# A change to a kernel

A Trainium2 kernel in Tile. Each change is traced through the code before it is run; then its result is given, and at the end why.

## The inputs

The reference program's inputs, by name, type and shape:

~~~text
L0_attn_x: float32 [4, 2048, 512]
L0_attn_input_weights: float32 [512, 512]
L0_attn_xis: float32 [512]
L0_attn_proj_matrix: float32 [512, 512]
L0_ffn_router_w: float32 [512, 64]
L0_ffn_gate_w: float32 [64, 512, 256]
L0_ffn_up_w: float32 [64, 512, 256]
L0_ffn_down_w: float32 [64, 256, 512]
L0_ffn_shared_gate_w: float32 [512, 256]
L0_ffn_shared_up_w: float32 [512, 256]
L0_ffn_shared_down_w: float32 [256, 512]
~~~

## The kernel

This version passes the check below.

~~~python
from contextlib import ExitStack
import concourse.bass as bass
import concourse.tile as tile
from concourse import mybir
from concourse.bass import ts
from concourse.masks import make_identity, make_upper_triangular
from concourse._compat import with_exitstack
FP = mybir.dt.float32
FPR = mybir.dt.float32r
I32 = mybir.dt.int32
AF = mybir.ActivationFunctionType
ALU = mybir.AluOpType
AX = mybir.AxisListType
PSUM = bass.MemoryType.PSUM
DRAM = bass.MemoryType.DRAM
P = 128
T = 8192
H = 512
R = 512
E = 64
I = 256
G = 8
EG = E // G
TG = 4
K = 8
CAP = 256
SCALE = 2.5
EPS = 1e-5
TB = 512
NB = T // TB
NS = TB // P
KC = H // P
RC = R // P
IC = I // P
NH = CAP // P
SLOTS4 = 40
UT = TB // 2
GAP = 5
NCH = T // P
TE = 4
TPAD = T + CAP
XW = H + E + 1
NEG = -1.0e30
TAKEN = -3.0e38
AFTER = mybir.DependencyInfo(mybir.DependencyClass.Sync, mybir.DependencyReason.DATA)
ORDER = mybir.DependencyInfo(mybir.DependencyClass.NoSync, mybir.DependencyReason.DATA)
@with_exitstack
def rfs_attention_moe_kernel(
    ctx: ExitStack,
    tc: tile.TileContext,
    x: bass.AP,
    iw: bass.AP,
    xis: bass.AP,
    proj: bass.AP,
    rw: bass.AP,
    gw: bass.AP,
    uw: bass.AP,
    dw: bass.AP,
    sgw: bass.AP,
    suw: bass.AP,
    sdw: bass.AP,
    out: bass.AP,
):
    nc = tc.nc
    xf = x.flatten_outer_dims()
    const = ctx.enter_context(tc.tile_pool(name="const", bufs=1))
    dram = ctx.enter_context(tc.tile_pool(name="dram", bufs=1, space=DRAM))
    ps_tr = ctx.enter_context(tc.tile_pool(name="ps_tr", bufs=2, space=PSUM))
    ps_mm = ctx.enter_context(tc.tile_pool(name="ps_mm", bufs=4, space=PSUM))
    ps_sm = ctx.enter_context(tc.tile_pool(name="ps_sm", bufs=2, space=PSUM))
    four = ctx.enter_context(tc.tile_pool(name="four", bufs=SLOTS4))
    rows = ctx.enter_context(tc.tile_pool(name="rows", bufs=4))
    rt = ctx.enter_context(tc.tile_pool(name="rt", bufs=1))
    act = ctx.enter_context(tc.tile_pool(name="act", bufs=4))
    def kib4(shape, name, dt=FPR):
        return four.tile(shape, dt, tag="four", name=name)
    xnw = dram.tile([TPAD, XW], FP, name="xnw")
    turned = dram.tile([NB // 2, 2, P, KC, TB], FP, name="turned")
    attn = dram.tile([NB // 2 * TB, H], FP, name="attn")
    upto = dram.tile([NCH * E, P], FP, name="upto")
    norms = dram.tile([NB + 1, TB], FP, name="norms")
    def upper(dst, src):
        return nc.scalar.copy(dst, src)
    def rest(dst, src, hi, on=nc.vector):
        return on.tensor_tensor(dst, src, hi.bitcast(FP), ALU.subtract)
    def products(ps, w, v, start, stop):
        n = len(w)
        for part, (a, b) in enumerate(((0, 0), (0, 1), (1, 0))):
            for c in range(n):
                last["pe"] = nc.tensor.matmul(
                    ps,
                    w[c][a],
                    v[c][b],
                    start=(start and part == 0 and c == 0),
                    stop=(stop and part == 2 and c == n - 1),
                )
        return last["pe"]
    def behind(a, b):
        tc.add_manual_dep(a.ins, b.ins.name, ORDER, reason="what a needs comes late")
    def in_turn(*group):
        for a in group:
            for b in last.get("pool", ()):
                behind(a, b)
        last["pool"] = group
    class Chunks:
        def __init__(self, n, name, dt=FPR, cols=TB):
            self.per = 1024 // cols
            self.t = [kib4([P, self.per, cols], name, dt) for _ in range(n // self.per)]
        def __getitem__(self, c):
            return self.t[c // self.per][:, c % self.per, :]
    def parts(pair, n, cols=slice(None)):
        hi, lo = pair
        return [(hi[c][:, cols], lo[c][:, cols]) for c in range(n)]
    def load_rows(src, name, at_once=2):
        xb = Chunks(NS, name, FP)
        for k, t in enumerate(xb.t):
            for s in range(0, 2, at_once):
                r0 = (2 * k + s) * P
                nc.sync.dma_start(
                    t[:, s : s + at_once, :],
                    src[r0 : r0 + at_once * P, :].rearrange("(s p) d -> p s d", p=P),
                )
        return xb
    def load_tokens(b):
        return load_rows(xf[ts(b, TB), :], "xb")
    def store_rows(b, k, xb):
        r0 = b * TB + k * UT
        return nc.sync.dma_start(
            out[r0 : r0 + UT, :].rearrange("(s p) d -> p s d", p=P), xb.t[k]
        )
    last = {}
    late_blocks = range(1, NB - 1, 2)
    last_stored = late_blocks[-1]
    wi = load_rows(iw, "wi", 1)
    ab = const.tile([P, RC], FP, name="ab")
    nc.sync.dma_start(ab, xis.rearrange("(c p) -> p c", p=P))
    pj = load_rows(proj, "pj")
    xbs = {0: load_tokens(0)}
    rw_sb = kib4([P, KC, E], "rw_sb", FP)
    nc.sync.dma_start(rw_sb, rw.rearrange("(c p) e -> p c e", p=P))
    def load_shared_gates():
        sgu = [kib4([P, KC, I], "sgu", FP) for _ in range(2)]
        for t, w in zip(sgu, (sgw, suw)):
            nc.sync.dma_start(t, w.rearrange("(c p) i -> p c i", p=P))
        return sgu
    def load_shared_down():
        sd = kib4([P, IC, H], "sd", FP)
        nc.sync.dma_start(sd, sdw.rearrange("(c p) h -> p c h", p=P))
        return sd
    xbs[1] = load_tokens(1)
    sgu = load_shared_gates()
    sd = load_shared_down()
    ident = const.tile([P, P], FP, name="ident")
    make_identity(nc, ident)
    ident_r = const.tile([P, P], FPR, name="ident_r")
    nc.gpsimd.tensor_copy(ident_r, ident)
    tri = kib4([P, P], "tri", FP)
    make_upper_triangular(nc, tri, 1.0, diag=True)
    tri_r = const.tile([P, P], FPR, name="tri_r")
    nc.gpsimd.tensor_copy(tri_r, tri)
    ones_r = const.tile([P, P], FPR, name="ones_r")
    nc.gpsimd.memset(tri, 1.0)
    nc.gpsimd.tensor_copy(ones_r, tri)
    earlier = const.tile([P, G, G], FP, name="earlier")
    nc.vector.memset(earlier, 1.0)
    nc.gpsimd.affine_select(
        out=earlier,
        in_=earlier,
        pattern=[[1, G], [-1, G]],
        compare_op=ALU.is_gt,
        fill=0.0,
        base=0,
        channel_multiplier=0,
    )
    slot_i = rt.tile([P, NH], I32, tag="we", name="slot_i", bufs=4)
    nc.gpsimd.iota(slot_i, pattern=[[P, NH]], base=0, channel_multiplier=1)
    slot = const.tile([P, NH], FP, name="slot")
    nc.gpsimd.tensor_copy(slot, slot_i)
    erow_i = kib4([P, E], "erow_i", I32)
    nc.gpsimd.iota(erow_i, pattern=[[1, E]], base=-E, channel_multiplier=0)
    erow = const.tile([P, E], FP, name="erow")
    nc.gpsimd.tensor_copy(erow, erow_i)
    taken = const.tile([P, E], FP, name="taken")
    nc.vector.memset(taken, 0.0)
    begun = [const.tile([P, NS, E], FP, name=f"begun{h}") for h in range(NH)]
    for t in begun:
        nc.gpsimd.memset(t, 0.0)
    zrow = rows.tile([P, XW], FP, tag="xw", name="zrow")
    nc.gpsimd.memset(zrow, 0.0)
    nc.gpsimd.memset(zrow[:, XW - 1 :], 1.0)
    for n in range(NH):
        nc.sync.dma_start(xnw[T + n * P : T + n * P + P, :], zrow)
    for n in range(NH):
        nc.sync.dma_start(out[T + n * P : T + n * P + P, :], zrow[:, :H])
    def inverse_root(y, v, on):
        a = rt.tile([P, NS], FP, tag="a", name="a", bufs=2)
        yi = y.bitcast(I32)
        nc.vector.tensor_scalar(yi, v.bitcast(I32), 1, None, ALU.logical_shift_right)
        last["seed"] = nc.vector.tensor_scalar(
            yi, yi, -1.0, float(0x5F3759DF), ALU.mult, ALU.add
        )
        for _ in range(3):
            on.tensor_tensor(a, y, v, ALU.mult)
            on.tensor_tensor(a, a, y, ALU.mult)
            on.tensor_scalar(a, a, -0.5, 1.5, ALU.mult, ALU.add)
            on.tensor_tensor(y, a, y, ALU.mult)
    SQ = 32
    padded = [const.tile([P, SQ], FP, name=f"padded{n}") for n in range(3)]
    for t in padded:
        nc.gpsimd.memset(t, 0.0)
    def as_row(n, cols):
        sq = rt.tile([P, SQ], FP, tag="sq", name="sq32", bufs=2)
        behind(nc.vector.transpose(sq, cols), last["rest"])
        row = norms[n].rearrange("(s k i) -> k s i", s=NS, i=SQ)
        for k in range(P // SQ):
            nc.sync.dma_start(row[k], sq[k * SQ : k * SQ + NS, :])
    def across(n):
        q = rt.tile([P, TB], FP, tag="q", name="q", bufs=3)
        nc.sync.dma_start(q, norms[n].partition_broadcast(P))
        return q
    def statistics(rows_of, after=NS * [None]):
        mv = rt.tile([P, NS, 2], FP, tag="mv", name="mv", bufs=2)
        for s in range(NS):
            st = rt.tile([P, 6], FP, tag="st", name="st", bufs=4)
            last["stats"] = nc.vector.bn_stats(st, rows_of[s])
            if after[s] is not None:
                behind(last["stats"], after[s])
            nc.vector.bn_aggr(mv[:, s, :], st)
        return mv
    def roots(b, mv, on=nc.gpsimd):
        ve = rt.tile([P, NS], FP, tag="ve", name="ve", bufs=2)
        nc.vector.tensor_scalar(ve, mv[:, :, 1], EPS, None, ALU.add)
        rstd = rt.tile([P, NS], FP, tag="rstd", name="rstd", bufs=2)
        inverse_root(rstd, ve, on)
        shift = rt.tile([P, NS], FP, tag="shift", name="shift", bufs=2)
        on.tensor_tensor(shift, mv[:, :, 0], rstd, ALU.mult)
        last["shift"] = on.tensor_scalar(shift, shift, -1.0, None, ALU.mult)
        q1 = rt.tile([P, NS], FP, tag="q1", name="q1", bufs=2)
        nc.gpsimd.tensor_tensor(q1, mv[:, :, 1], rstd, ALU.mult)
        nc.gpsimd.tensor_tensor(q1, q1, rstd, ALU.mult)
        nc.gpsimd.tensor_scalar(padded[b % 2][:, :NS], q1, -0.5 * H, None, ALU.mult)
        return rstd, shift
    def normalize(b, rstd, shift):
        xb = xbs[b]
        xw = [rows.tile([P, NH, XW], FP, tag="xw", name="xw") for _ in range(NS // NH)]
        for s in range(NS):
            normed_s = nc.scalar.activation(
                xw[s // NH][:, s % NH, :H],
                xb[s],
                AF.Identity,
                bias=shift[:, s : s + 1],
                scale=rstd[:, s : s + 1],
            )
            behind(normed_s, last["upper"])
        if b % 2:
            for k in range(TB // UT):
                store_rows(b, k, xb)
            del xbs[b]
        return xw
    def turn(src, name, pools=((ps_tr, "tr"),), after=None):
        hi = Chunks(KC, name + "_h")
        lo = Chunks(KC, name + "_l")
        for kc in range(KC):
            pool, tag = pools[kc % len(pools)]
            ps = pool.tile([P, TB], FP, tag=tag, name="ps_x")
            for s in range(NS):
                last["turn"] = nc.tensor.transpose(ps[:, ts(s, P)], src(s)[:, ts(kc, P)], ident)
                if after is not None:
                    behind(last["turn"], after)
                    after = None
            last["upper"] = upper(hi[kc], ps)
            last["rest"] = rest(lo[kc], ps, hi[kc])
        return hi, lo
    xTs = {}
    def look_up(b):
        xw = normed.pop(b)
        xT = turn(
            lambda s: xw[s // NH][:, s % NH, :],
            "xT",
            ((ps_tr, "tr"), (ps_sm, "sm")) if b else ((ps_mm, "mm"),),
            last["pe"],
        )
        if b % 2:
            for n, part in enumerate(xT):
                for k, t in enumerate(part.t):
                    nc.sync.dma_start(turned[b // 2, n, :, 2 * k : 2 * k + 2, :], t.bitcast(FP))
        yield
        pl = ps_sm.tile([P, TB], FP, tag="sm", name="ps_l")
        for n, v in enumerate(xT):
            for kc in range(KC):
                logits = nc.tensor.matmul(
                    pl,
                    rwp[:, kc].rearrange("p t e -> p (t e)"),
                    v[kc],
                    start=(n == 0 and kc == 0),
                    stop=(n == 1 and kc == KC - 1),
                )
                if n == 0 and kc == 0:
                    behind(logits, last["pe"])
        lt = act.tile([P, TB], FP, tag="t", name="lt")
        nc.scalar.copy(lt, pl)
        as_row(b, padded[b % 2])
        if b % 2 == 0:
            xTs[b] = xT
        yield
        pt = ps_sm.tile([P, NS, 2, E], FP, tag="sm", name="ps_lt")
        for s in range(NS):
            back = nc.tensor.transpose(
                pt[:, s].rearrange("p t e -> p (t e)"), lt[:, ts(s, P)], ident
            )
            if s == 0:
                behind(back, last["pe"])
        four_t = kib4([P, 4, NS, E], "lt4", FP)
        lg, lr, gt_t, eq_t = (four_t[:, k] for k in range(4))
        nc.scalar.copy(lr, pt[:, :, 1, :])
        nc.vector.tensor_tensor(lg, pt[:, :, 0, :], lr, ALU.add)
        for k, t in enumerate(xw):
            nc.scalar.activation(
                t[:, :, H : H + E], lg[:, k * NH : k * NH + NH, :], AF.Exp, scale=-1.0
            )
        yield
        gm = rt.tile([P, NS, G], FP, tag="gm", name="gm")
        nc.vector.tensor_reduce(
            gm, lg.rearrange("p s (g e) -> p s g e", e=EG), AX.X, ALU.max
        )
        other = gm.unsqueeze(2).to_broadcast([P, NS, G, G])
        own = gm.unsqueeze(3).to_broadcast([P, NS, G, G])
        gt, eq = (t.rearrange("p s (g h) -> p s g h", h=G) for t in (gt_t, eq_t))
        nc.vector.tensor_tensor(gt, other, own, ALU.is_gt)
        nc.vector.tensor_tensor(eq, other, own, ALU.is_equal)
        nc.vector.tensor_tensor(
            eq, eq, earlier.unsqueeze(1).to_broadcast([P, NS, G, G]), ALU.mult
        )
        nc.vector.tensor_tensor(gt, gt, eq, ALU.add)
        rank = rt.tile([P, NS, G], FP, tag="rank", name="rank")
        nc.vector.tensor_reduce(rank, gt, AX.X, ALU.add)
        pen = rt.tile([P, NS, G], FP, tag="pen", name="pen")
        nc.vector.tensor_scalar(pen, rank, float(TG), NEG, ALU.is_ge, ALU.mult)
        ml = lr
        nc.vector.tensor_tensor(
            ml.rearrange("p s (g e) -> p s g e", e=EG),
            lg.rearrange("p s (g e) -> p s g e", e=EG),
            pen.unsqueeze(3).to_broadcast([P, NS, G, EG]),
            ALU.add,
        )
        yield
        mr = gt_t
        top = rt.tile([P, NS, K], FP, tag="top", name="top", bufs=2)
        for s in range(NS):
            nc.vector.max(top[:, s, :], ml[:, s, :])
            nc.vector.match_replace(mr[:, s, :], top[:, s, :], ml[:, s, :], TAKEN)
        mask_r = rt.tile([P, NS, E], FPR, tag="mask", name="mask_r")
        nc.vector.tensor_scalar(mask_r, mr, TAKEN * 0.9, None, ALU.is_le)
        mask = mask_r.bitcast(FP)
        prior_r = rt.tile([P, NS, E], FPR, tag="prior", name="prior_r")
        prior = prior_r.bitcast(FP)
        nc.vector.tensor_copy(prior_r[:, 0, :], taken)
        for s in range(1, NS):
            nc.vector.tensor_tensor(
                prior_r[:, s, :], prior[:, s - 1, :], mask[:, s - 1, :], ALU.add
            )
        nc.vector.tensor_tensor(taken, prior[:, NS - 1, :], mask[:, NS - 1, :], ALU.add)
        yield
        yield
        pb = ps_sm.tile([P, NS, E], FP, tag="sm", name="ps_b")
        counted = nc.tensor.matmul(
            pb.rearrange("p s e -> p (s e)"),
            ones_r,
            prior_r.rearrange("p s e -> p (s e)"),
            start=True,
            stop=True,
        )
        behind(counted, last["pe"])
        pu = ps_sm.tile([P, NS // 2, P], FP, tag="sm", name="ps_u")
        for q in range(NS // 2):
            for part, (w, v) in enumerate(((mask_r, tri_r), (prior_r, ones_r))):
                nc.tensor.matmul(
                    pu[:, q, :],
                    w[:, 2 * q : 2 * q + 2, :].rearrange("p s e -> p (s e)"),
                    v,
                    start=part == 0,
                    stop=part == 1,
                )
        cu = rt.tile([P, NS // 2, P], FP, tag="cu", name="cu")
        nc.scalar.copy(cu, pu)
        nc.sync.dma_start(upto[ts(b, NS * E), :].rearrange("(q p) t -> p q t", p=P), cu)
        nc.scalar.activation(top, top, AF.Exp, scale=-1.0)
        nc.vector.tensor_scalar(top, top, 1.0, None, ALU.add)
        nc.vector.reciprocal(top, top)
        den = rt.tile([P, NS], FP, tag="den", name="den")
        nc.vector.tensor_reduce(den, top, AX.X, ALU.add)
        for k, t in enumerate(xw):
            nc.vector.tensor_scalar(
                t[:, :, H + E], den[:, k * NH : k * NH + NH], 1e-9, 1.0 / SCALE, ALU.max, ALU.mult
            )
            nc.sync.dma_start(
                xnw[b * TB + k * NH * P : b * TB + (k + 1) * NH * P, :].rearrange(
                    "(s p) d -> p s d", p=P
                ),
                t,
            )
        yield
        for h in range(NH):
            nc.vector.scalar_tensor_tensor(
                begun[h], pb, slot[:, h : h + 1], begun[h], ALU.is_le, ALU.add
            )
    def projected(v, rc, ps):
        products(ps, parts(pT, KC, ts(rc, P)), v, True, True)
    def exponent(dst, nsq, rc, ps):
        return nc.vector.scalar_tensor_tensor(
            dst, nsq, ab[:, rc : rc + 1], ps, ALU.mult, ALU.add
        )
    def gated(dst, g, u):
        nc.scalar.activation(dst, g, AF.Tanh, scale=0.5)
        nc.vector.scalar_tensor_tensor(dst, dst, 1.0, g, ALU.add, ALU.mult)
        nc.vector.scalar_tensor_tensor(dst, dst, 0.5, u, ALU.mult, ALU.mult)
    def feature(fT, v, nsq, rc, ps):
        f = act.tile([P, TB], FP, tag="t", name="f")
        projected(v, rc, ps)
        exponent(f, nsq, rc, ps)
        nc.scalar.activation(f, f, AF.Exp, scale=ab[:, rc : rc + 1])
        upper(fT[0][rc], f)
        last["dve"] = rest(fT[1][rc], f, fT[0][rc])
    def attended(po, fT, s, start):
        return products(po, parts(fT, RC, ts(s, P)), parts(fW, RC), start, True)
    def dense(b, xT, whole, w, rows_of):
        (sgu_h, sgu_l), (sd_h, sd_l) = w
        nsq = across(b) if whole else None
        hT = [kib4([P, IC, TB], "hT") for _ in range(2)]
        v = parts(xT, KC)
        for ic in range(IC):
            gu = []
            for n in range(2):
                ps = ps_mm.tile([P, TB], FP, tag="mm", name="ps_gu")
                wn = [(sgu_h[n][:, c, ts(ic, P)], sgu_l[n][:, c, ts(ic, P)]) for c in range(KC)]
                products(ps, wn, v, True, True)
                gu.append(ps)
            g, u = gu
            r = act.tile([P, TB], FP, tag="t", name="r")
            gated(r, g, u)
            upper(hT[0][:, ic, :], r)
            last["dve"] = rest(hT[1][:, ic, :], r, hT[0][:, ic, :])
            yield
        sds = [(sd_h[:, c, :], sd_l[:, c, :]) for c in range(IC)]
        xb, y = rows_of()
        done = []
        def shared(s, stop):
            po = ps_mm.tile([P, H], FP, tag="mm", name="ps_o")
            wn = [(hT[0][:, c, ts(s, P)], hT[1][:, c, ts(s, P)]) for c in range(IC)]
            products(po, wn, sds, True, stop)
            return po
        def finish(s, po):
            if y is not None:
                nc.vector.tensor_tensor(xb[s], xb[s], y[s], ALU.add)
            last["dve"] = nc.vector.tensor_tensor(xb[s], po, xb[s], ALU.add)
            done.append(s)
            if b == last_stored:
                r0 = b * TB + s * P
                nc.sync.dma_start(out[r0 : r0 + P, :], xb[s])
            elif s ^ 1 in done:
                store_rows(b, s // 2, xb)
        if whole:
            fT = Chunks(RC, "fT"), Chunks(RC, "fT")
            for rc in range(RC):
                ps = ps_mm.tile([P, TB], FP, tag="mm", name="ps_f")
                feature(fT, v, nsq, rc, ps)
                yield
        for s in range(NS):
            po = shared(s, not whole)
            if whole:
                attended(po, fT, s, False)
            finish(s, po)
            yield
    def fetch_block(b):
        xT = Chunks(KC, "xT_h"), Chunks(KC, "xT_l")
        for n, part in enumerate(xT):
            for k, t in enumerate(part.t):
                nc.sync.dma_start(t.bitcast(FP), turned[b // 2, n, :, 2 * k : 2 * k + 2, :])
        return xT
    def late_attention(blocks):
        blocks = list(blocks)
        nxt = fetch_block(blocks[0]), across(blocks[0])
        yield
        for n, b in enumerate(blocks):
            xu, nsq = nxt
            fT = Chunks(RC, "fU"), Chunks(RC, "fU")
            for rc in range(RC):
                ps = ps_sm.tile([P, TB], FP, tag="sm", name="ps_fu")
                feature(fT, parts(xu, KC), nsq, rc, ps)
                yield
            if n + 1 < len(blocks):
                nxt = fetch_block(blocks[n + 1]), across(blocks[n + 1])
            for s in range(NS):
                if s % 2 == 0:
                    yb = kib4([P, 2, H], "yb", FP)
                po = ps_sm.tile([P, H], FP, tag="sm", name="ps_y")
                attended(po, fT, s, True)
                last["dve"] = nc.vector.tensor_copy(yb[:, s % 2, :], po)
                if "down" in last:
                    behind(last["dve"], last["down"])
                if s % 2:
                    r0 = (b // 2) * TB + (s // 2) * UT
                    nc.sync.dma_start(
                        attn[r0 : r0 + UT, :].rearrange("(s p) d -> p s d", p=P), yb
                    )
                yield
    added = []
    def chain(group):
        for n, a in enumerate(group):
            for b in group[:n]:
                tc.declare_no_dep(a.ins, b.ins, reason="different rows")
            for b in added[-1] if added else ():
                tc.add_manual_dep(a.ins, b.ins.name, AFTER, reason="rows in common")
        added.append(group)
    wmv = statistics(wi)
    wT = turn(lambda s: wi[s], "wT", ((ps_tr, "tr"), (ps_sm, "sm")))
    wq = const.tile([P, NS], FP, name="wq")
    nc.gpsimd.tensor_tensor(wq, wmv[:, :, 0], wmv[:, :, 0], ALU.mult)
    nc.gpsimd.tensor_tensor(wq, wq, wmv[:, :, 1], ALU.add)
    nc.gpsimd.tensor_scalar(padded[2][:, :NS], wq, -0.5 * H, None, ALU.mult)
    as_row(NB, padded[2])
    wn = across(NB)
    pT = turn(lambda s: pj[s], "pT", ((ps_mm, "mm"),))
    rwp = const.tile([P, KC, 2, E], FPR, name="rwp")
    behind(upper(rwp[:, :, 0, :], rw_sb), last["upper"])
    rest(rwp[:, :, 1, :], rw_sb, rwp[:, :, 0, :], nc.gpsimd)
    normed = {}
    normed[0] = normalize(0, *roots(0, statistics(xbs[0], NS * [last["rest"]]), nc.vector))
    first = last["shift"]
    roots1 = roots(1, statistics(xbs[1], NS * [first]))
    seed1 = last["seed"]
    def split(t, name, after=(None, None)):
        hi, lo = kib4(list(t.shape), name + "_h"), kib4(list(t.shape), name + "_l")
        for a, b in zip((upper(hi, t), rest(lo, t, hi)), after):
            if b is not None:
                behind(a, b)
        return hi, lo
    def split_gates(gu):
        return list(zip(*(split(t, "gu") for t in gu)))
    def split_down(d):
        return split(d, "d")
    sgate = split(sgu[0], "gu", (None, seed1))
    ps_w = []
    for rc in range(RC):
        pool, tag = ((ps_sm, "sm"), (ps_tr, "tr"))[rc // 2]
        ps_w.append(pool.tile([P, H], FP, tag=tag, name="ps_f"))
        projected(parts(wT, KC), rc, ps_w[rc])
    late = look_up(0)
    next(late)
    upper0 = last["upper"]
    sup = split(sgu[1], "gu", (upper0, last["rest"]))
    fw = Chunks(RC, "fw", FP)
    for rc in range(RC):
        exponents = exponent(fw[rc], wn, rc, ps_w[rc])
        behind(exponents, last["rest"])
    normed[1] = normalize(1, *roots1)
    shared_w = list(zip(sgate, sup)), split(sd, "d", (upper0, exponents))
    eab = const.tile([P, RC], FP, name="eab")
    nc.scalar.activation(eab, ab, AF.Exp)
    coef = const.tile([P, RC], FP, name="coef")
    nc.vector.scalar_tensor_tensor(coef, eab, 1.0 / R, eab, ALU.mult, ALU.mult)
    next(late)
    next(late)
    fW = Chunks(RC, "fW_h"), Chunks(RC, "fW_l")
    def features_w(rc):
        f = fw[rc]
        behind(nc.scalar.activation(f, f, AF.Exp, scale=ab[:, rc : rc + 1]), upper0)
        behind(nc.vector.tensor_scalar(f, f, coef[:, rc : rc + 1], None, ALU.mult), first)
        upper(fW[0][rc], f)
        rest(fW[1][rc], f, fW[0][rc])
    line = const.tile([P, E, NH], I32, name="line")
    first_of = const.tile([P, E, NH], FP, name="first_of")
    who = const.tile([P, E, NH], I32, name="who")
    def chunks():
        for h in range(NH):
            j = rt.tile([P, E], FP, tag="j", name="j")
            nc.vector.tensor_reduce(j, begun[h].rearrange("p s e -> p e s"), AX.X, ALU.add)
            nc.vector.scalar_tensor_tensor(line[:, :, h], j, float(E), erow, ALU.mult, ALU.add)
            nc.vector.tensor_scalar(first_of[:, :, h], j, float(P), -float(P), ALU.mult, ALU.add)
    def find(at, e):
        for h in range(NH):
            in_turn(
                nc.gpsimd.indirect_dma_start(
                    out=at[:, e % TE, h, :],
                    out_offset=None,
                    in_=upto,
                    in_offset=bass.IndirectOffsetOnAxis(ap=line[:, e, h : h + 1], axis=0),
                )
            )
    def tokens_of(n, at, after):
        sl = slot.unsqueeze(1).to_broadcast([P, TE, NH])
        less = nc.vector.tensor_tensor(
            at, at, sl.unsqueeze(3).to_broadcast([P, TE, NH, P]), ALU.is_le
        )
        behind(less, after)
        tok = rt.tile([P, TE, NH], FP, tag="tok", name="tok", bufs=2)
        nc.vector.tensor_reduce(tok, at, AX.X, ALU.add)
        nc.vector.tensor_tensor(tok, tok, first_of[:, ts(n, TE), :], ALU.add)
        own = rt.tile([P, TE, NH], FP, tag="sown", name="sown", bufs=2)
        nc.vector.scalar_tensor_tensor(own, tok, float(T), sl, ALU.is_ge, ALU.mult)
        nc.vector.tensor_tensor(who[:, ts(n, TE), :], tok, own, ALU.add)
    def seek():
        chunks()
        ats = {}
        for e in range(E + TE):
            n, k = divmod(e, TE)
            if e < E:
                if k == 0:
                    ats[n] = kib4([P, TE, NH, P], "at", FP)
                find(ats[n], e)
            if k == 1 and n:
                tokens_of(n - 1, ats.pop(n - 1), last["dve"])
            yield
    def load_gates(e):
        gu = [kib4([P, KC, I], "gu", FP) for _ in range(2)]
        for t, w in zip(gu, (gw, uw)):
            nc.sync.dma_start(t, w[e].rearrange("(c p) i -> p c i", p=P))
        return gu
    def load_down(e):
        d = kib4([P, IC, H], "d", FP)
        nc.sync.dma_start(d, dw[e].rearrange("(c p) h -> p c h", p=P))
        return d
    def gather(e):
        xgs[e] = rows.tile([P, NH, XW], FP, tag="xw", name="xg")
        for h in range(NH):
            in_turn(
                nc.gpsimd.indirect_dma_start(
                    out=xgs[e][:, h, :],
                    out_offset=None,
                    in_=xnw,
                    in_offset=bass.IndirectOffsetOnAxis(ap=who[:, e, h : h + 1], axis=0),
                )
            )
    def turn_slots(e):
        xg = xgs.pop(e)
        xr = xg.bitcast(FPR)
        gp = [kib4([P, KC, CAP], "gT") for _ in range(2)]
        for c2 in range(KC // 2):
            pr = ps_tr.tile([P, 2, CAP], FPR, tag="tr", name="ps_t")
            ps = pr.bitcast(FP)
            for c in range(2):
                for h in range(NH):
                    turned_s = nc.tensor.transpose(
                        pr[:, c, ts(h, P)], xr[:, h, ts(c2 * 2 + c, P)], ident_r
                    )
                    if e == 0:
                        behind(turned_s, last["pe"])
            cs = slice(2 * c2, 2 * c2 + 2)
            upper(gp[0][:, cs, :], ps)
            turned_r = rest(gp[1][:, cs, :], ps, gp[0][:, cs, :])
        we = rt.tile([P, NH], FP, tag="we", name="we", bufs=4)
        shares = nc.vector.scalar_tensor_tensor(
            we, xg[:, :, H + e], 1.0, xg[:, :, H + E], ALU.add, ALU.mult
        )
        behind(shares, turned_r)
        nc.vector.reciprocal(we, we)
        wes[e] = we
        return gp
    def hidden(e, gp, w):
        hi, lo = w
        v = [(gp[0][:, c, :], gp[1][:, c, :]) for c in range(KC)]
        gu = []
        for n in range(2):
            ps = ps_mm.tile([P, IC, CAP], FP, tag="mm", name="ps_gu")
            for ic in range(IC):
                wn = [(hi[n][:, c, ts(ic, P)], lo[n][:, c, ts(ic, P)]) for c in range(KC)]
                products(ps[:, ic, :], wn, v, True, True)
            gu.append(ps)
        g, u = gu
        sg = act.tile([P, IC, CAP], FP, tag="t", name="sg")
        gated(sg, g, u)
        hp = kib4([P, 2, IC, CAP], "ehT")
        upper(hp[:, 0], sg)
        last["dve"] = rest(hp[:, 1], sg, hp[:, 0])
        return hp
    def down(e, hp, w):
        dh, dl = w
        group = []
        ye = yes[e % len(yes)]
        for h in range(NH):
            po = ps_mm.tile([P, H], FP, tag="mm", name="ps_e")
            products(
                po,
                [(hp[:, 0, c, ts(h, P)], hp[:, 1, c, ts(h, P)]) for c in range(IC)],
                [(dh[:, c, :], dl[:, c, :]) for c in range(IC)],
                True,
                True,
            )
            nc.scalar.activation(ye[:, h, :], po, AF.Copy, scale=wes[e][:, h : h + 1])
            now = nc.gpsimd.indirect_dma_start(
                out=out,
                out_offset=bass.IndirectOffsetOnAxis(ap=who[:, e, h : h + 1], axis=0),
                in_=ye[:, h, :],
                in_offset=None,
                compute_op=ALU.add,
            )
            group.append(now)
        chain(group)
        in_turn(*group)
    xgs, wes, gps, gates, downs, gws, dws, hps = ({} for _ in range(8))
    slots = seek()
    rest_of = late_attention(late_blocks)
    rest_steps = len(late_blocks) * (RC + NS)
    fronts = {0: late}
    xbs[2] = load_tokens(2)
    step = 0
    def routing(t):
        for b in sorted(fronts):
            if next(fronts[b], fronts) is fronts:
                del fronts[b]
        b, k = divmod(t + GAP, GAP)
        if k == (b == 1) and b < NB:
            fronts[b] = look_up(b)
            next(fronts[b])
        if k == GAP - 3 and b + 1 < NB:
            normed[b + 1] = normalize(b + 1, *roots(b + 1, statistics(xbs[b + 1])))
        if k == 1 and b + 2 < NB:
            xbs[b + 2] = load_tokens(b + 2)
    for b in range(0, NB, 2):
        for n, _ in enumerate(dense(b, xTs.pop(b), True, shared_w, lambda: (xbs.pop(b), None))):
            if b == 0 and n < RC:
                features_w(n)
            routing(step)
            step += 1
            if b == NB - 2:
                if n in (0, 2):
                    gates[n // 2] = load_gates(n // 2)
                if n == 4:
                    downs[0] = load_down(0)
                if n == 3:
                    next(rest_of)
                if n == 8:
                    for k in range(RC):
                        for _ in range(2):
                            next(slots)
                        next(rest_of)
                    for e in range(4):
                        gather(e)
    for n in range(NS):
        next(rest_of)
        if n < 2:
            next(slots)
        if n == 0:
            gws[0] = split_gates(gates.pop(0))
    rest_steps -= RC + NS
    gps[0] = turn_slots(0)
    yes = [kib4([P, NH, H], "ye", FP) for _ in range(3)]
    def ends():
        order = [NB - 1, *late_blocks]
        def one(b, w, xT, y, early):
            def fetch():
                return load_rows(out[ts(b, TB), :], "xo"), y
            got = fetch() if early else None
            whole = b not in late_blocks
            return dense(b, xT, whole, w, lambda: got or fetch()), 2 + whole * RC + NS
        raw, w = (load_shared_gates(), load_shared_down()), []
        cur, left = one(order[0], w, fetch_block(order[0]), None, False)
        yield
        w += [split_gates(raw[0]), split_down(raw[1])]
        yield
        ahead = 0
        for n in range(len(order)):
            nxt = None
            if n + 1 < len(order):
                b = order[n + 1]
                fetched = fetch_block(b), load_rows(attn[ts(b // 2, TB), :], "y")
            for k in range(ahead, left):
                next(cur)
                if k == 2 and n + 1 < len(order):
                    nxt, steps = one(b, w, *fetched, True)
                if nxt is not None and k in (left - 4, left - 2):
                    next(nxt)
                yield
            next(cur, None)
            if nxt is not None:
                cur, left, ahead = nxt, steps, 2
    last_of = ends()
    for i in range(E + 1):
        if i + 2 < E:
            gates[i + 2] = load_gates(i + 2)
        if i + 1 < E:
            downs[i + 1] = load_down(i + 1)
        if i < E:
            hps[i] = hidden(i, gps.pop(i), gws.pop(i))
        next(slots, None)
        if i + 4 < E:
            gather(i + 4)
        if i + 1 < E:
            gps[i + 1] = turn_slots(i + 1)
            gws[i + 1] = split_gates(gates.pop(i + 1))
        for _ in range(rest_steps * i // E, rest_steps * (i + 1) // E):
            next(rest_of, None)
        if i >= E - 2:
            next(last_of)
        if i == E:
            next(last_of)
        if i > 0:
            down(i - 1, hps.pop(i - 1), dws.pop(i - 1))
        if i < E:
            dws[i] = split_down(downs.pop(i))
            if i == E - 2:
                last["down"] = last["rest"]
    for _ in last_of:
        pass
_INS = [
    "L0_attn_x",
    "L0_attn_input_weights",
    "L0_attn_xis",
    "L0_attn_proj_matrix",
    "L0_ffn_router_w",
    "L0_ffn_gate_w",
    "L0_ffn_up_w",
    "L0_ffn_down_w",
    "L0_ffn_shared_gate_w",
    "L0_ffn_shared_up_w",
    "L0_ffn_shared_down_w",
]
def kernel(**inputs):
    import numpy as _np
    import concourse.bacc as _bacc
    import concourse.tile as _tile
    from concourse import mybir as _mybir
    from concourse.bass_utils import run_bass_kernel_spmd as _run
    nc = _bacc.Bacc("TRN2", target_bir_lowering=False, num_devices=1)
    arrays, args = {}, []
    for name in _INS:
        a = _np.ascontiguousarray(inputs[name])
        arrays[f"in_{name}_dram"] = a
        args.append(
            nc.dram_tensor(f"in_{name}_dram", a.shape, _mybir.dt.from_np(a.dtype), kind="ExternalInput").ap()
        )
    args.append(nc.dram_tensor("out_0_dram", (TPAD, H), FP, kind="ExternalOutput").ap())
    with _tile.TileContext(nc) as tc:
        rfs_attention_moe_kernel(tc, *args)
    r = _run(nc, [arrays], core_ids=[0])
    return r.results[0]["out_0_dram"][:T].reshape(inputs["L0_attn_x"].shape)
~~~

## The check

Each version is built for the chip and then run in the instruction-level simulator with its race detector on. The run must end, and the outputs must be finite and agree with the reference within bounds. A version can fail by a data race, a semaphore race, a deadlock, NaN or inf, wrong values, a read of memory that it has not written, or a refusal by the build. The simulator fills memory that was never written with NaN and refuses most reads of bytes that still belong to an earlier tile. Tile gives a tile its slot at its first write; tiles of one tag take their slots in the order in which the code first writes them, while other ready work may be reordered; a deadlock over slots is found when the kernel is built. The race detector takes semaphore waits and drains, with what follows from them, as order. Queue order serves between TensorE's matmuls and transposes, except in the row-tile case below; on another engine it does not order a compute instruction's write after an earlier compute instruction's read, whatever the distance. It also counts as data races, when nothing orders them, two engines on one PSUM bank and 32-partition quadrant, reads included; two matmuls from different row tiles of one tiling mode into one bank and quadrant; and two Pool instructions in which different Q7 cores both read or both write the same 16 partitions, the cores being counted from each operand's start partition. A wait on an engine's compute instruction covers its earlier compute instructions. Most reads of SBUF or PSUM bytes last written under another tensor's name are refused, padding included.

## Change 1, to the kernel above

~~~diff
--- before.py
+++ after.py
@@ -451,7 +451,7 @@
             return po
         def finish(s, po):
             if y is not None:
-                nc.vector.tensor_tensor(xb[s], xb[s], y[s], ALU.add)
+                behind(nc.vector.tensor_tensor(xb[s], xb[s], y[s], ALU.add), last["dve"])
             last["dve"] = nc.vector.tensor_tensor(xb[s], po, xb[s], ALU.add)
             done.append(s)
             if b == last_stored:
@@ -531,7 +531,9 @@
     seed1 = last["seed"]
     def split(t, name, after=(None, None)):
         hi, lo = kib4(list(t.shape), name + "_h"), kib4(list(t.shape), name + "_l")
-        for a, b in zip((upper(hi, t), rest(lo, t, hi)), after):
+        both = upper(hi, t), rest(lo, t, hi)
+        last["split"] = both[1]
+        for a, b in zip(both, after):
             if b is not None:
                 behind(a, b)
         return hi, lo
@@ -764,11 +766,12 @@
             if n + 1 < len(order):
                 b = order[n + 1]
                 fetched = fetch_block(b), load_rows(attn[ts(b // 2, TB), :], "y")
+            whole = n == 0
             for k in range(ahead, left):
                 next(cur)
                 if k == 2 and n + 1 < len(order):
                     nxt, steps = one(b, w, *fetched, True)
-                if nxt is not None and k in (left - 4, left - 2):
+                if nxt is not None and k in (left - 4 - whole, left - 2):
                     next(nxt)
                 yield
             next(cur, None)
@@ -799,7 +802,7 @@
         if i < E:
             dws[i] = split_down(downs.pop(i))
             if i == E - 2:
-                last["down"] = last["rest"]
+                last["down"] = last["split"]
     for _ in last_of:
         pass
 _INS = [
~~~

### Trace

1. The diff, hunk by hunk.
 - `finish`: the add `xb[s] += y[s]` gains an ORDER edge to `last["dve"]`. It touches the "xo" and "y" tiles of pool `four`.
 - `split`: the two calls move into `both`, and `last["split"]` keeps the vector subtract.
 - `ends`: a new local `whole = n == 0`; the first early step of `nxt` moves from `left - 4` to `left - 4 - whole`. It touches tags "four" (hT), "mm" and "t".
 - Main loop: `last["down"]` becomes `last["split"]` in place of `last["rest"]`.

2. `behind(a, b)` makes `a` follow `b`, with NoSync. In `finish` the tensor_tensor is built first, then `last["dve"]` is read, so `b` is older in the code. Every writer of `last["dve"]` is a vector instruction: `rest(...)` with default `on=nc.vector`, `nc.vector.tensor_copy`, `nc.vector.tensor_tensor`. The name exists long before, set by `dense` of block 0. Both ends sit on one engine.

3. Could this edge hide a real dependency that needs a semaphore? `y` is not None only for late blocks. At s=0, `b` is the subtract of some hT; at s=1 it is normally the add into `xb[0]`, or a subtract of the next block's hT. `xb[1]` is the other half of the tile, `t[:, 1, :]`, so no bytes are shared. The following `xb[s] = po + xb[s]` does read the result, but that pair carries no manual edge and Tile tracks it. No order by data is replaced.

4. `split`: is the evaluation order altered? Before, the tuple was built inside `zip` as upper, then rest; `both` builds the same two in the same order. `after` was evaluated by the caller in both forms. `both[1]` is on VectorE, since no `on` is passed. No operand changes.

5. `last["down"]` is set at the end of i=62, after `split_down(downs.pop(62))`, whose `split` call is the latest. The reader is in `late_attention`. `rest_steps` = 7*8 - 8 = 48. At i=62 the range is 46..47 and precedes the assignment; at i=63 it is 47..48, one step; at i=64, 48*65//64 = 48, none. So exactly one instruction is bound: the yb copy for block 13, s=3. It now follows the subtract that writes `d_l` of expert 62.

6. Can that subtract wait for a slot that the copy must free? Live `four` tiles, in code order, at that split: fW 4, pT 4, yes 2, fU 4, yb 1, shared raw 3, block 15's xT 4, gws[63] 4, raw downs[62] and downs[63] 2, gT[63] 2, ehT[62] 1, d_h and d_l 2. The sum is 33, below SLOTS4 = 40. The other holders have only readers earlier in the code. The subtract therefore does not need yb or fU freed, and the new edge closes no cycle. The ps_y tile of tag "sm" waits on the copy, but turn_slots uses "tr" and hidden/down use "mm"; nothing the subtract needs passes through it.

7. `ends`, n=0: block 15 is not in `late_blocks`, so left = 2 + 4 + 4 = 10, ahead = 0. `nxt` is made at k=2; the steps now fall at k=5 and k=8 (before: 6 and 8). That is still two, matching `ahead = 2`. For n=1: whole is False, left = 6, k runs 2..5, with steps at 2 and 4. The last n=7 has nxt None. `one` has its own local `whole`, so the outer name does not leak in.

8. What does nxt's first step read at k=5? Its xT came from `fetch_block(1)` at k=0, and `w` was filled before the loop by `w += [...]`. `got` was loaded at k=2, after down(63) in code. All is written before use.

9. Slots at k=5: fW 4, pT 4, w 6, cur xT 4, hT 2, fT 4, xo 2, nxt xT 4, y 2, xo 2, hT 2 = 36, even counting pT and xT as held. The tags "mm" and "t" have 4 buffers: feature's ps_f is consumed by its own exponent, then ps_gu takes two, read by `gated`. None of these waits for a later step. At i=64, before down(63), the total is about 32. The hT tiles move ahead of s=0's matmuls, which add no `four` tile.

10. PSUM banks, engines and operand layouts are unchanged; Tile derives the semaphores from the new order. Values are unchanged too: `y` is still added before `po`.

11. The riskiest new item is the edge from the yb copy to expert 62's split. It is closed by the 33 of 40 slots and by `b` being older in the code; the earlier hT step closes with 36 of 40. No fault was found, so the forecast is a pass.

Verdict before the run: it passes the check (chance of passing: 93 in 100).

### Result

The version passed the check. It also gave the right result on a Trainium2 chip.

## Why change 1 passed

A near version read memory that it had not written, or went out of bounds:

~~~text
RuntimeError: Attempt to read data for sbuf tensor gu_h_335 (id: 75) accessed memory that's uninitialized
~~~

From that version to this one:

~~~diff
--- before.py
+++ after.py
@@ -532,6 +532,7 @@
     def split(t, name, after=(None, None)):
         hi, lo = kib4(list(t.shape), name + "_h"), kib4(list(t.shape), name + "_l")
-        last["split"] = rest(lo, t, hi)
-        for a, b in zip((upper(hi, t), last["split"]), after):
+        both = upper(hi, t), rest(lo, t, hi)
+        last["split"] = both[1]
+        for a, b in zip(both, after):
             if b is not None:
                 behind(a, b)
~~~

The easiest place to break was `split`. Its vector half, `rest(lo, t, hi)`, computes `t` minus `hi.bitcast(FP)`, so it reads the tile that `upper(hi, t)` writes. Tile takes its dependencies from the order in which the calls are traced. The line `both = upper(hi, t), rest(lo, t, hi)` evaluates left to right, so the copy into `hi` is traced first and the subtract becomes a tracked read after write. `last["split"] = both[1]` then only picks up an instruction already made.

The near version shows what that order prevents. It saved the subtract first, in `last["split"] = rest(lo, t, hi)`, and called `upper(hi, t)` only afterwards inside `zip`. The subtract then had no earlier writer of `hi`, and the message names the tile: `gu_h_335` is uninitialized. The name comes from `name + "_h"` with `"gu"`, so it is the `hi` of a gate or up weight; the reader is likely that `rest`, since the message names no instruction. The rule comes from the code and the message.

The other edits only order or move work. Both new `behind` edges point to VectorE instructions built earlier. In `ends`, the first block's early steps move from k = 6, 8 to 5, 8, still two, as `ahead = 2` needs.

The trace in hindsight. Step 4 decided it: `both` "builds the same two in the same order". It did not add that the second reads `hi`, which is why that order matters.

Step 3 is false in "at s=0, `b` is the subtract of some hT". For each of the seven late blocks, `b` at s=0 is the previous block's s=3 add in `finish`, which comes after the last early `next(nxt)`. It is also false that at s=1 `b` is "normally the add into `xb[0]`": in six of seven blocks it is the next block's hT subtract, issued at k=2, and only block 13 has the add. Both are older VectorE instructions, so the conclusion stands.

The counts 48, 33 and 36 recount correctly. The result settles the slot doubts: no deadlock was found.

To carry over. When a helper's calls are regrouped to save one returned instruction, check that the call writing a tile is still traced before the call reading it; here `upper` must precede `rest`.
